# A change to a kernel

A Trainium2 kernel in raw Bass. Each change is traced through the code before it is run; then its result is given, and at the end why.

## The inputs

From the reference program:

~~~python
kernel_name = 'mk_perceiver_d2_seqx_r8_2a135c'
~~~

The reference program's inputs, by name, type and shape:

~~~text
x: float32 [32, 64, 128]
ctx_1024: float32 [32, 1601, 128]
L0_xattn_Wq: float32 [128, 128]
L0_xattn_Wk: float32 [128, 128]
L0_xattn_Wv: float32 [128, 128]
L0_xattn_Wo: float32 [128, 128]
L0_attn_ln_gamma: float32 [128]
L0_attn_ln_beta: float32 [128]
L0_attn_W_in: float32 [512, 128]
L0_attn_conv_w: float32 [256, 1, 4]
L0_attn_conv_b: float32 [256]
L0_attn_W_out: float32 [128, 256]
L0_attn_A: float32 [16, 16]
L0_attn_Bm: float32 [16, 256]
L0_attn_Cm: float32 [16, 256]
L0_ffn_ln1_w: float32 [128]
L0_ffn_ln1_b: float32 [128]
L0_ffn_in_proj_w: float32 [384, 128]
L0_ffn_in_proj_b: float32 [384]
L0_ffn_out_proj_w: float32 [128, 128]
L0_ffn_out_proj_b: float32 [128]
L0_ffn_ln2_w: float32 [128]
L0_ffn_ln2_b: float32 [128]
L0_ffn_router_w: float32 [8, 128]
L0_ffn_w1: float32 [8, 128, 256]
L0_ffn_w2: float32 [8, 256, 128]
L1_xattn_Wq: float32 [128, 128]
L1_xattn_bq: float32 [128]
L1_xattn_Wk: float32 [128, 128]
L1_xattn_bk: float32 [128]
L1_xattn_Wv: float32 [128, 128]
L1_xattn_bv: float32 [128]
L1_xattn_Wo: float32 [128, 128]
L1_xattn_bo: float32 [128]
L1_attn_qkv_w: float32 [384, 128]
L1_attn_proj_w: float32 [128, 128]
L1_attn_proj_b: float32 [128]
L1_attn_slopes: float32 [16]
L1_ffn_norm1_w: float32 [128]
L1_ffn_norm2_w: float32 [128]
L1_ffn_Wq: float32 [128, 128]
L1_ffn_Wdkv: float32 [64, 128]
L1_ffn_Wuk: float32 [128, 64]
L1_ffn_Wuv: float32 [128, 64]
L1_ffn_Wo: float32 [128, 128]
L1_ffn_ln_g: float32 [64]
L1_ffn_ln_b: float32 [64]
L1_ffn_gate_w: float32 [4, 128]
L1_ffn_gate_b: float32 [4]
L1_ffn_W1: float32 [4, 512, 128]
L1_ffn_b1: float32 [4, 512]
L1_ffn_W2: float32 [4, 128, 512]
L1_ffn_b2: float32 [4, 128]
~~~

## The kernel

This version passes the check below. Parts that the changes do not touch are left out, as marked.

~~~python
from contextlib import ExitStack
import numpy as np
import concourse.bass as bass
from concourse import mybir
F32 = mybir.dt.float32
F32R = mybir.dt.float32r
BF16 = mybir.dt.bfloat16
U32 = mybir.dt.uint32
ALU = mybir.AluOpType
ACT = mybir.ActivationFunctionType
AX = mybir.AxisListType
P = 128
B, S, D = 32, 64, 128
T = B * S
H, HD = 16, 8
KEYS = 1601
TILES = T // P
SLOTS = 4
SCALE = float(HD) ** -0.5
NEG = -1.0e30
COLS = ["L0_attn_ln_gamma", "L0_attn_ln_beta", "L0_ffn_ln1_w", "L0_ffn_ln1_b", "L0_ffn_ln2_w", "L0_ffn_ln2_b",
        "L0_ffn_bq", "L0_ffn_bk", "L1_xattn_bq", "L1_xattn_bk", "L1_ffn_norm1_w", "L1_ffn_norm2_w",
        "L1_ffn_ln_g", "L1_ffn_ln_b", "conv_b0", "conv_b1", "L1_xattn_bv", "L0_ffn_bv"]
ROWS = ["L0_ffn_bv", "L0_ffn_out_proj_b", "L1_xattn_bv", "L1_xattn_bo", "L1_attn_proj_b"]
# ... lines 25 to 31 left out
def attention_phase(nc, dr, name, *, x_in, outs, L=S, by_position=False, second_norm=None, gamma=None, beta=None,
# ... lines 33 to 37 left out
    HR = H // 2
# ... lines 39 to 43 left out
    with ExitStack() as st:
        def sb(n, shape, dt=F32):
            return st.enter_context(nc.sbuf_tensor(f"{name}_{n}", shape, dt))
        sems = []
        def sem(n):
            sems.append(nc.alloc_semaphore(f"{name}_{n}"))
            return sems[-1]
        WQK = 4 if rope else 2
        w_in = sb("w_in", [P, WQK + 1, P])
        w_out = sb("w_out", [P, P])
        cols = sb("cols", [P, len(COLS)])
        brow = sb("brow", [1, len(ROWS), P])
        ones = sb("ones", [1, P])
        ident = sb("ident", [P, P])
# ... lines 58 to 60 left out
        head_mask = sb("head_mask", [P, HR])
# ... lines 62 to 71 left out
        bv_wide = sb("bv_wide", [P, P]) if v_bias else None
# ... lines 73 to 76 left out
        c_t = [sb(f"c{s}", [P, P]) for s in per] if ctx is not None else None
# ... lines 78 to 107 left out
        ps = [st.enter_context(nc.psum_tensor(f"{name}_ps{s}", [P, 2, 512], F32)) for s in per]
# ... lines 109 to 113 left out
        bv_spread = sem("bv_spread")
# ... lines 115 to 119 left out
        x_loaded = [sem(f"x_loaded{s}") for s in per]
# ... lines 121 to 125 left out
        h_ready = sem("h_ready")
# ... lines 127 to 142 left out
        q_ready = sem("q_ready")
# ... lines 144 to 162 left out
        loads = [(ident, dr["ident"]), (cols, dr["cols"]), (w_in, dr[w][:, 0:WQK + 1, :]), (w_out, dr[w][:, WQK + 1, :]),
# ... lines 164 to 172 left out
        xv = (tiles_by_position if by_position else tiles_by_batch)(x_in)
# ... lines 174 to 216 left out
        with nc.Block() as block:
# ... lines 218 to 303 left out
            def _(act):
# ... lines 305 to 323 left out
                def copy_turned(i, g):
                    for s in slots_of(g):
                        act.wait_ge(hT_in_psum, count(i, s))
                        src = repeated(ps[s][:, 1, 2 * P:3 * P], hT[s])
# ... lines 328 to 358 left out
                def copy_probs(i, g):
                    for s in slots_of(g):
                        act.wait_ge(probsT_in_psum, count(i, s))
                        nc.scalar.activation(probsT[s][:].rearrange("p g n -> p (g n)"),
                                             ps[s][:].rearrange("p a n -> p (a n)")[:, 0:NG * P], ACT.Copy).then_inc(probsT_ready, 1)
                def copy_att(i, g):
                    for s in slots_of(g):
                        act.wait_ge(attT_in_psum, count(i, s))
                        nc.scalar.activation(attT[s][:], ps[s][:, 0, 2 * P:3 * P], ACT.Copy).then_inc(attT_ready, 1)
# ... lines 368 to 371 left out
            def _(dve):
                def bias_rows():
                    if alibi:
                        dve.wait_ge(weights_loaded, 16 * len(loads))
                        nc.vector.tensor_tensor(bias_full[:].rearrange("p r (h k) -> p (r h) k", h=HR),
                                                dist[:].unsqueeze(1).broadcast_to([P, H, L]),
                                                slopes[:].unsqueeze(2).broadcast_to([P, H, L]), ALU.mult).then_inc(alibi_ready, 1)
# ... lines 379 to 382 left out
                def stats(i, g):
                    for s in slots_of(g):
                        dve.wait_ge(x_loaded[s], (i + 1) * (16 * LOADS))
# ... lines 386 to 391 left out
                def normalise(i, g):
                    dve.wait_ge(rstd_ready, i * GROUPS + g + 1)
                    for s in slots_of(g):
# ... lines 395 to 401 left out
                        nc.vector.tensor_scalar(h[s][:], x_t[s][:], mv[g][:, at, 0:1], rstd[g][:, 0, at:at + 1],
                                                ALU.subtract, ALU.mult).then_inc(h_ready, 1)
# ... lines 404 to 413 left out
                def normalise_latent(i, g):
                    if latent:
                        dve.wait_ge(lat_rstd, i * GROUPS + g + 1)
                        if i == 0 and g == 0:
                            dve.wait_ge(lat_zeroed, SLOTS)
# ... lines 419 to 422 left out
                def split_qkv(i, g):
                    if i == 0 and g == 0:
                        dve.wait_ge(weights_loaded, 16 * len(loads))
                    for s in slots_of(g):
                        dve.wait_ge(qk_in_psum, count(i, s))
                        q_ps, k_ps = ps[s][:, 0, 0:P], ps[s][:, 0, P:2 * P]
                        if rope:
# ... lines 430 to 435 left out
                            nc.vector.tensor_tensor(qT[s][:], qT[s][:], qR[s][:], ALU.add).then_inc(q_ready, 1)
# ... lines 437 to 457 left out
                def finish(i, g):
# ... lines 459 to 472 left out
            def _(pe):
                pe.wait_ge(weights_loaded, 16 * len(loads))
                pe.wait_ge(consts_ready, 6)
                if o_bias:
                    if v_bias:
                        pe.wait_ge(bv_spread, 1)
# ... lines 479 to 481 left out
                def turn(i, g):
                    for s in slots_of(g):
                        pe.wait_ge(hn_ready, count(i, s))
                        nc.tensor.transpose(ps[s][:, 1, 2 * P:3 * P], hn[s][:], ident[:]).then_inc(hT_in_psum, 1)
# ... lines 486 to 490 left out
                def turn_latent(i, g):
                    if latent:
                        for s in slots_of(g):
                            pe.wait_ge(lat_ready, count(i, s))
                            nc.tensor.transpose(ps[s][:, 1, P:2 * P], lat[s][:], ident[:]).then_inc(latT_in_psum, 1)
                def project(i, g):
                    if o_bias and i == 0 and g == 0:
                        pe.wait_ge(bias_ready, 1)
                    for s in slots_of(g):
# ... lines 500 to 505 left out
                        else:
                            if ctx is not None:
                                pe.wait_ge(x_loaded[s], (i + 1) * (16 * LOADS))
# ... lines 509 to 528 left out
                def score_bias(i, g):
# ... lines 530 to 535 left out
                    for s in slots_of(g):
                        pe.wait_ge(v_ready, count(i, s))
                        pe.wait_ge(k_ready, count(i, s))
                        pe.wait_ge(q_ready, count(i, s))
# ... lines 540 to 545 left out
                def scores(i, g):
                    for s in slots_of(g):
                        pe.wait_ge(k_spread, count(i, s))
                        for b in range(NB):
                            for r in range(2):
                                rows = slice(r * 64, (r + 1) * 64)
# ... lines 552 to 569 left out
                def weigh(i, g):
                    if i == 0 and g == 0:
                        pe.wait_ge(v_ones, SLOTS)
# ... lines 573 to 580 left out
                def turn_att(i, g):
                    for s in slots_of(g):
                        pe.wait_ge(att_ready, count(i, s))
                        nc.tensor.transpose(ps[s][:, 0, 2 * P:3 * P], att[s][:], ident[:]).then_inc(attT_in_psum, 1)
# ... lines 585 to 592 left out
def moe_phase(nc, dr, name, *, x_in, base_in, out, E, w1, w2, router, norm, gamma, beta=None, act_func=None,
              b1=None, b2=None, gate_b=None, top=2, by_position=False):
    TC = 4
    CH = TILES // TC
# ... lines 597 to 599 left out
    with ExitStack() as st:
        def sb(n, shape, dt=F32):
            return st.enter_context(nc.sbuf_tensor(f"{name}_{n}", shape, dt))
        sems = []
        def sem(n):
            sems.append(nc.alloc_semaphore(f"{name}_{n}"))
            return sems[-1]
# ... lines 607 to 609 left out
        cols = sb("cols", [P, len(COLS)])
        ident = sb("ident", [P, P])
# ... lines 612 to 618 left out
        ones = sb("ones", [1, P])
# ... lines 620 to 643 left out
        pool_consts = sem("pool_consts")
        x_loaded = sem("x_loaded")
# ... lines 646 to 678 left out
        loads = [(rt_s, dr[router]), (cols, dr["cols"]), (ident, dr["ident"]), (iota, dr["iota"])]
        if b1:
            loads += [(b1_s, dr[b1]), (b2_s, dr[b2]), (gb_s, dr[gate_b])]
        xv = x_in.rearrange("(i t p) d -> i p t d", t=TC, p=P)
# ... lines 683 to 691 left out
        with nc.Block() as block:
            @block.sync
            def _(sp):
                sp.dma_start(xa[:], xv[0]).then_inc(x_loaded, 16)
                for dst, src in loads:
                    sp.dma_start(dst[:], src).then_inc(weights_loaded, 16)
                sp.dma_start(w1_s[:], dr[w1]).then_inc(w1_loaded, 16)
                sp.dma_start(w2_s[:], dr[w2]).then_inc(w2_loaded, 16)
                sp.dma_start(base[:], bv[0]).then_inc(base_loaded, 16)
                def step(i, ahead):
                    if ahead:
                        sp.wait_ge(hn_ready, i * TC + TC)
                        sp.sem_inc(wait_carried, 1)
                        sp.dma_start(xa[:], xv[i + 1]).then_inc(x_loaded, 16)
# ... lines 706 to 717 left out
            def _(pool):
                pool.sem_inc(stored, 1)
                nc.gpsimd.memset(ones[:], 1.0).then_inc(pool_consts, 1)
                if top == 2:
                    nc.gpsimd.memset(euler[:], float(np.e))
                nc.gpsimd.memset(lg[:], -3.0e38).then_inc(pool_consts, 1)
                nc.gpsimd.memset(half[:, 0], -0.5).then_inc(pool_consts, 1)
                nc.gpsimd.memset(half[:, 1], 1e-6 if norm == "rms" else 1e-5).then_inc(pool_consts, 1)
                pool.wait_ge(pool_consts, 4)
# ... lines 727 to 743 left out
            def _(act):
                act.wait_ge(weights_loaded, 16 * len(loads))
# ... lines 746 to 771 left out
            def _(dve):
                dve.sem_inc(y_used, 2)
                dve.wait_ge(weights_loaded, 16 * len(loads))
                dve.wait_ge(pool_consts, 4)
                def norm_tiles(i):
                    dve.wait_ge(x_loaded, i * 16 + 16)
# ... lines 778 to 871 left out
            def _(pe):
                pe.wait_ge(weights_loaded, 16 * len(loads))
                pe.wait_ge(pool_consts, 4)
# ... lines 875 to 908 left out
                if b2:
                    nc.tensor.matmul(y_ps[:, 0, 0, 0:E * P], ones[:], b2_s[:], start=True, stop=True)
                    nc.tensor.matmul(y_ps[:, 0, 1, 0:E], ones[:], gb_s[:], start=True, stop=True).then_inc(rows_in_psum, 1)
# ... lines 912 to 916 left out
def state_space_phase(nc, dr, name, *, x_in, out):
    TC = 4
    CH = TILES // TC
# ... lines 920 to 923 left out
    with ExitStack() as st:
        def sb(n, shape, dt=F32):
            return st.enter_context(nc.sbuf_tensor(f"{name}_{n}", shape, dt))
        sems = []
        def sem(n):
            sems.append(nc.alloc_semaphore(f"{name}_{n}"))
            return sems[-1]
# ... lines 931 to 937 left out
        cols = sb("cols", [P, len(COLS)])
        ident = sb("ident", [P, P])
# ... lines 940 to 965 left out
        pool_consts = sem("pool_consts")
        x_loaded = sem("x_loaded")
# ... lines 968 to 972 left out
        h_ready = sem("h_ready")
# ... lines 974 to 999 left out
        loads = [(w_in[:], dr["ssm_w_in"]), (w_out[:], dr["ssm_w_out"]), (w_b[:], dr["ssm_b"]), (w_c[:], dr["ssm_c"]),
                 (a_pow[:, 0], dr["ssm_a"]), (at_pow[:, 0], dr["ssm_at"]), (taps[:], dr["ssm_taps"]),
                 (cols[:], dr["cols"]), (ident[:], dr["ident"])]
        xv = x_in.rearrange("(i t p) d -> i p t d", t=TC, p=P)
# ... lines 1004 to 1006 left out
        with nc.Block() as block:
            @block.sync
            def _(sp):
                sp.dma_start(x_t[:], xv[0]).then_inc(x_loaded, 16)
                for dst, src in loads:
                    sp.dma_start(dst, src).then_inc(weights_loaded, 16)
                with sp.Fori(1, CH) as i:
                    sp.wait_ge(x_used, i * TC + 1)
                    sp.sem_inc(wait_carried, 1)
                    sp.dma_start(x_t[:], xv[i]).then_inc(x_loaded, 16)
# ... lines 1017 to 1022 left out
            def _(pool):
                nc.gpsimd.memset(half[:, 0], -0.5).then_inc(pool_consts, 1)
                nc.gpsimd.memset(half[:, 1], 1e-5).then_inc(pool_consts, 1)
                pool.wait_ge(pool_consts, 2)
# ... lines 1027 to 1036 left out
            def _(act):
                act.wait_ge(weights_loaded, 16 * len(loads))
# ... lines 1039 to 1057 left out
            def _(dve):
                dve.sem_inc(x_used, 1)
                with dve.Fori(0, CH) as i:
                    dve.wait_ge(x_loaded, i * 16 + 16)
# ... lines 1062 to 1068 left out
                    for t in range(TC):
                        nc.vector.tensor_scalar(h[:, t], x_t[:, t], mv[:, t, 0:1], rstd[:, 1, t:t + 1],
                                                ALU.subtract, ALU.mult).then_inc(h_ready, 1)
                    for t in range(TC):
                        dve.wait_ge(h_ready, i * TC + t + 1)
# ... lines 1074 to 1086 left out
                dve.wait_ge(weights_loaded, 16 * len(loads))
# ... lines 1088 to 1095 left out
                for m, (j, n) in enumerate(work):
                    src = xp[:, n, j].rearrange("p (b t) -> p b t", t=S)
                    dst = conv[:, n, j].rearrange("p (b t) -> p b t", t=S)
# ... lines 1099 to 1120 left out
                def finish(j):
# ... lines 1122 to 1142 left out
            def _(pe):
                pe.sem_inc(hT_in_psum, 1)
                pe.wait_ge(weights_loaded, 16 * len(loads))
# ... lines 1146 to 1191 left out
def cross_attention_phase(nc, dr, name, *, x_in, out):
    TC, CH = 4, 4
    CK = [(c * 400, 400 if c < 3 else KEYS - 1200) for c in range(4)]
    KT = [(t * P, min(P, KEYS - t * P)) for t in range(-(-KEYS // P))]
    NT = len(KT)
    NC = len(CK)
    VG = [KT[g:g + 4] for g in range(0, NT, 4)]
    PAIRS = H // 2
    Q = 2 * S
    VW = 32
    BLOCKS = 4
    BC = H // BLOCKS * S
    PARTS = 3
    MAX_ROW = PARTS * 32
# ... lines 1206 to 1211 stand in the diff
                  A27 S20 V2 A28 A29 S21 S22 A30 S23 V3 A31 O0 S24 S25 M0 P8 P9 P10 P11 P12"""
    ACT_ORDER = """c0 e0 k0 v0 e1 e2 e3 e4 e5 k1 e6 e7 e8 e9 e10 e11 k2 e12 e13 e14 v1 k3 e15 e16 e17 e18 e19 e20 v2 e21 e22
                   e23 e24 v3 e25"""
    DVE_ORDER = """a0 a1 a2 a3 a4 a5 a6 a7 a8 a9 a10 a11 a12 a13 a14 a15 a16 a17 a18 a19 a20 r0 a21 a22 a23 a24 a25 a26 a27 a28
                   a29 a30 a31 y0 m0"""
    PE_STEPS, ACT_STEPS, DVE_STEPS = ([(s[0], int(s[1:])) for s in o.split()] for o in (PE_ORDER, ACT_ORDER, DVE_ORDER))
    NH = 2 * NT
    SLOTS, SCORES, EXPOS = 4, 3, 6
    BEHIND = {u for n, (kind, u) in enumerate(PE_STEPS) if kind == "P" and n < PE_STEPS.index(("P", 0))}
    RING = [s for s in PE_STEPS if s[0] in "AKVDOM"]
    for kind, n, order in (("A", UNITS, PE_STEPS), ("S", NH, PE_STEPS), ("K", NC, PE_STEPS), ("V", NC, PE_STEPS),
                           ("e", NH, ACT_STEPS), ("k", NC, ACT_STEPS), ("v", NC, ACT_STEPS), ("a", UNITS, DVE_STEPS)):
        assert [u for k, u in order if k == kind] == list(range(n))
    with ExitStack() as st:
# ... lines 1226 to 1228 left out
        def sem(n, to=sems):
            to.append(nc.alloc_semaphore(f"{name}_{n}"))
            return to[-1]
        w_kv = sb("w_kv", [P, 2, P])
        cols = sb("cols", [P, len(COLS)])
        ident = sb("ident", [P, P])
        w_o = sb("w_o", [P, 2, 2, P])
        head_mask = sb("head_mask", [P, H])
        q_all = sb("q_all", [P, T])
        q_copies = sb("q_copies", [MAX_ROW, BLOCKS, T])
        x_res = sb("x_res", [P, TILES, P])
        c_t = [sb(f"c{n}", [P, KEYS]) for n in range(2)]
        k_hi = sb("k_hi", [P, KEYS + 1], F32R)
        k_block = [sb(f"k_block{n}", [KR, BLOCKS, KEYS], F32R) for n in range(2)]
        v_t = [sb(f"v{n}", [P, NT, PAIRS, VW]) for n in range(2)]
        ctx = dr["ctxT"]
        c_loaded = [sem(f"c_loaded{n}") for n in range(2)]
        zeroed = sem("zeroed")
        zeroed_next = sem("zeroed_next")
        w_q = sb("w_q", [P, P])
        w_q3 = sb("w_q3", [P, BLOCKS, MAX_ROW])
        bq3 = sb("bq3", [MAX_ROW, BLOCKS])
        bq_scaled = sb("bq_scaled", [P, 1])
        bq3_scaled = sb("bq3_scaled", [MAX_ROW, BLOCKS])
        w_ot = sb("w_ot", [P, P])
        brow = sb("brow", [1, P])
        ones = sb("ones", [1, P])
        half = sb("half", [P, 2, TC])
        bv_wide = sb("bv_wide", [P, P])
        o_bias = sb("o_bias", [P, P])
# ... lines 1259 to 1265 stand in the diff
        o_bias_in_psum = sem("o_bias_in_psum")
        o_bias_ready = sem("o_bias_ready")
        x_loaded = [sem(f"x_loaded{n}") for n in range(CH)]
        stats_ready = sem("stats_ready")
        moments_ready = sem("moments_ready")
        eps_added = sem("eps_added")
        rstd_ready = sem("rstd_ready")
        h_ready = sem("h_ready")
        hT_in_psum = sem("hT_in_psum")
        hT_ready = sem("hT_ready")
        q_in_psum = sem("q_in_psum")
        q_ready = sem("q_ready")
# ... lines 1278 to 1286 stand in the diff
        k_full = sb("k_full", [P, 2, CK[-1][1]])
        k_lo = sb("k_lo", [P, KEYS], F32R)
        q_block = [sb(f"q_block{n}", [KR, BLOCKS * BC], F32R) for n in range(2)]
        q_top = sb("q_top", [MAX_ROW, BLOCKS, S], F32R)
        q_rest = sb("q_rest", [MAX_ROW, BLOCKS, S])
        block_mask = sb("block_mask", [P, H // BLOCKS])
        q_bd_r = [sb(f"q_bd_r{n}", [P, H * S], F32R) for n in range(2)]
        part_max = sb("part_max", [P, PAIRS, NC])
        neg_max = sb("neg_max", [P, PAIRS])
        pair_mask = sb("pair_mask", [PAIRS, PAIRS])
        expo = [sb(f"expo{n}", [P, PAIRS * Q]) for n in range(EXPOS)]
# ... lines 1298 to 1304 left out
        ring = st.enter_context(nc.psum_tensor(f"{name}_ring", [P, SLOTS, 512], F32))
        ps_b = st.enter_context(nc.psum_tensor(f"{name}_ps_b", [P, SCORES, 512], F32))
# ... lines 1307 to 1322 left out
        k_lo_ready = sem("k_lo_ready")
# ... lines 1324 to 1338 left out
        def over_batches(eng, batch):
            batch(0, 0, prep=True, finish=False)
            batch(1, 1, prep=True, finish=True)
            with eng.Fori(1, B // 2 - 1) as i:
                batch(i * 2, 0, prep=True, finish=True)
                batch(i * 2 + 1, 1, prep=True, finish=True)
            batch(B - 2, 0, prep=True, finish=True)
            batch(B - 1, 1, prep=False, finish=True)
        def steps(order, prep, finish):
            for kind, u in order:
                if kind in "SPe" or (prep if kind in "AKVMkvam" else finish):
                    if finish or kind != "P" or u not in BEHIND:
                        yield kind, u
        with nc.Block() as block:
# ... lines 1353 to 1367 stand in the diff
                    sp.sem_inc(wait_carried, 1)
                    sp.dma_start(c_t[par][:], ctx[:, n] if first else ctx[:, bass.ds(n, 1)].rearrange("p a k -> p (a k)")).then_inc(c_loaded[par], 16)
                def spread_keys(n, par, half, first=False):
                    if half == 0 and not first:
# ... lines 1372 to 1374 left out
                    for part, src, ready in ((0, k_hi, k_ready), (2, k_hi, k_ready), (1, k_lo, k_lo_ready)):
                        sp.wait_ge(ready, n * NC + 2 * half + 2)
                        sp.sem_inc(wait_carried, 1)
                        for blk in range(BLOCKS):
                            sp.dma_start(k_block[par][part * 32:(part + 1) * 32, blk, a:a + w].bitcast(F32),
                                         src[blk * 32:(blk + 1) * 32, a:a + w].bitcast(F32)).then_inc(k_loaded[par], 16)
# ... lines 1381 to 1387 left out
                def batch(b, par, prep, finish):
                    if not (isinstance(b, int) and b >= B - 2):
                        load(b + 2, par)
                    if prep:
                        for half in range(2):
                            spread_keys(b + 1, 1 - par, half, isinstance(b, int) and b == 0)
                    if finish:
                        store(b - 1, 1 - par)
                over_batches(sp, batch)
# ... lines 1397 to 1399 left out
            @block.gpsimd
            def _(pool):
                def zero_next():
                    pool.wait_ge(q_spread, 1)
                    nc.gpsimd.memset(v_t[1][:], 0.0).then_inc(zeroed_next, 1)
# ... lines 1405 to 1412 stand in the diff
                    nc.gpsimd.tensor_tensor(rstd[:, 0, at], mv[:, at, 1], half[:, 1], ALU.add).then_inc(eps_added, 1)
                    pool.wait_ge(eps_added, i + 1)
                    nc.gpsimd.tensor_tensor(rstd[:, 1, at], rstd[:, 0, at], half[:, 0], ALU.pow).then_inc(rstd_ready, 1)
                def spread_first(n, par):
                    if isinstance(n, int) and n < 2:
                        pool.wait_ge(q_ready, 1)
                    if not (isinstance(n, int) and n < 2):
                        pool.wait_ge(first_in_psum, (n - 1) * UNITS)
                    qs = q_all[:, n * S:(n + 1) * S] if isinstance(n, int) else q_all[:, bass.ds(n * S, S)]
                    nc.gpsimd.tensor_tensor(q_bd_r[par][:].rearrange("p (h q) -> p h q", h=H),
                                            qs.unsqueeze(1).broadcast_to([P, H, S]),
                                            head_mask[:].unsqueeze(2).broadcast_to([P, H, S]), ALU.mult).then_inc(q_first_spread, 1)
                def spread_q(n, par):
# ... lines 1426 to 1433 left out
                    nc.gpsimd.tensor_tensor(q_rest[64:MAX_ROW], low, q_top[64:MAX_ROW].bitcast(F32), ALU.subtract).then_inc(q_rest_ready, 1)
# ... lines 1435 to 1438 left out
                    spread_part(q_block[par], q_rest[64:MAX_ROW], slice(64, MAX_ROW)).then_inc(q_spread, 1)
                def spread_part(dst, src, rows):
                    hb, n = H // BLOCKS, rows.stop - rows.start
                    return nc.gpsimd.tensor_tensor(dst[rows].rearrange("p (k h q) -> p k h q", k=BLOCKS, h=hb),
                                                   src.unsqueeze(2).broadcast_to([n, BLOCKS, hb, S]),
                                                   block_mask[rows].unsqueeze(1).unsqueeze(3).broadcast_to([n, BLOCKS, hb, S]), ALU.mult)
                def keys_low(n, c):
                    a, w = CK[c]
                    pool.wait_ge(k_full_ready, n * NC + c + 1)
                    nc.gpsimd.tensor_tensor(k_lo[:, a:a + w], k_full[:, c % 2, 0:w], k_hi[:, a:a + w].bitcast(F32),
                                            ALU.subtract).then_inc(k_lo_ready, 1)
                nc.gpsimd.memset(half[:, 0], -0.5).then_inc(pool_consts, 1)
                nc.gpsimd.memset(half[:, 1], 1e-5).then_inc(pool_consts, 1)
                nc.gpsimd.memset(ones[:], 1.0).then_inc(pool_consts, 1)
                nc.gpsimd.memset(v_t[0][:], 0.0).then_inc(zeroed, 1)
# ... lines 1454 to 1459 stand in the diff
                keys_low(0, 0)
                keys_low(0, 1)
                rstd_chunk(2)
                rstd_chunk(3)
                pool.wait_ge(q_weights_loaded, 16 * len(loads))
# ... lines 1465 to 1484 stand in the diff
                    if not prep:
                        return
                    keys_low(b + 1, 0)
                    spread_q(b + 1, 1 - par)
                    pool.wait_ge(q_spread, b + 2)
                    keys_low(b + 1, 1)
                    if not (isinstance(b, int) and b >= B - 2):
                        spread_first(b + 2, par)
                    keys_low(b + 1, 2)
                    keys_low(b + 1, 3)
                over_batches(pool, batch)
            @block.scalar
            def _(act):
                def key_chunk(n, par, c, src):
                    a, w = CK[c]
                    if c == 0 and not (isinstance(n, int) and n == 0):
                        act.wait_ge(k_loaded[1 - par], (n - 2 + par) * (PER_BATCH // 2) + PER_BATCH)
                    act.wait_ge(k_in_psum, n * NC + c + 1)
                    nc.scalar.activation(k_hi[:, a:a + w], src[:, 0:w], ACT.Identity, bias=col("L1_xattn_bk")).then_inc(k_ready, 1)
                    if not (isinstance(n, int) and n * NC + c < 2):
                        act.wait_ge(k_lo_ready, n * NC + c - 1)
                    nc.scalar.activation(k_full[:, c % 2, 0:w], src[:, 0:w], ACT.Identity, bias=col("L1_xattn_bk")).then_inc(k_full_ready, 1)
                def values(n, par, g, src):
                    if isinstance(n, int) and n == 1 and g == 0:
                        act.wait_ge(zeroed_next, 2)
                    if not (isinstance(n, int) and n < 2):
                        act.wait_ge(pv_done, (n - 2) * NT + min(4 * g + 4, NT))
                    act.wait_ge(v_in_psum, n * len(VG) + g + 1)
                    full = [t for t in VG[g] if t[1] == P]
                    for lo, cnt, rows in ((0, len(full), P), (len(full), len(VG[g]) - len(full), VG[g][-1][1])):
                        if cnt:
                            m = nc.scalar.activation(
                                v_t[par][0:rows, 4 * g + lo:4 * g + lo + cnt, :, 0:16].rearrange("p t j n -> p (t j) n"),
                                src[0:rows, lo * P:(lo + cnt) * P].rearrange("p (t n) -> p t n", n=16), ACT.Copy)
                    m.then_inc(v_ready, 1)
# ... lines 1520 to 1530 left out
                def copy_o(b):
                    act.wait_ge(pv_done, (b + 1) * NT)
                    nc.scalar.activation(o_sb[:], ps_o[:, 0:2 * Q], ACT.Copy).then_inc(o_copied, 1)
                def copy_turned(i):
                    act.wait_ge(hT_in_psum, i + 1)
                    if i >= 2:
                        act.wait_ge(q3_in_psum, (i - 1) * BLOCKS)
                    nc.scalar.activation(hT[i % 2], ps_o[:], ACT.Copy).then_inc(hT_ready, 1)
                def copy_queries(i):
                    at = slice(i * TC * P, (i + 1) * TC * P)
                    act.wait_ge(q_in_psum, i + 1)
                    nc.scalar.activation(q_all[:, at], ps_b[:, 0], ACT.Identity, scale=SCALE, bias=bq_scaled[:]).then_inc(q_ready, 1)
                    for blk in range(BLOCKS):
# ... lines 1544 to 1569 stand in the diff
                            exponential(b, u)
                        if kind == "k":
                            key_chunk(b + 1, 1 - par, u, slot("K", u))
                        if kind == "v":
                            values(b + 1, 1 - par, u, slot("V", u))
                        if kind == "c":
                            copy_o(b - 1)
                over_batches(act, batch)
                copy_o(B - 1)
            @block.vector
            def _(dve):
                def statistics(i):
                    dve.wait_ge(x_loaded[i], 16)
                    for t in range(i * TC, (i + 1) * TC):
                        nc.vector.bn_stats(mom[:, t], x_res[:, t]).then_inc(stats_ready, 1)
# ... lines 1585 to 1587 left out
                def normalise_rows(i):
# ... lines 1589 to 1591 left out
                    for t in range(TC):
                        n = i * TC + t
                        nc.vector.tensor_scalar(h[i % 2][:, t * P:(t + 1) * P], x_res[:, n], mv[:, n, 0:1], rstd[:, 1, n:n + 1],
                                                ALU.subtract, ALU.mult).then_inc(h_ready, 1)
# ... lines 1596 to 1602 left out
                def row_max(n, u, src):
                    c, j = divmod(u, PAIRS)
                    dve.wait_ge(first_in_psum, n * UNITS + u + 1)
                    nc.vector.tensor_reduce(part_max[:, j, c:c + 1], src[:, 0:CK[c][1]], AX.X, ALU.max).then_inc(first_max, 1)
# ... lines 1607 to 1617 left out
                def normalise(b, src):
                    dve.wait_ge(den_in_psum, b + 1)
                    nc.vector.reciprocal(r_sb[:], src[:, 0:2 * Q]).then_inc(rden_ready, 1)
                    dve.wait_ge(rden_ready, b + 1)
                    nc.vector.tensor_tensor(o_n[:], o_sb[:], r_sb[:], ALU.mult).then_inc(o_normed, 1)
                def finish_out(b, par, src):
# ... lines 1624 to 1628 left out
                    nc.vector.tensor_tensor(y[half], src[half, 0:P], tile, ALU.add).then_inc(out_ready, 1)
# ... lines 1630 to 1637 left out
                spread_max(0, 0, ring[:, 0])
                def batch(b, par, prep, finish):
                    for kind, u in steps(DVE_STEPS, prep, finish):
                        if kind == "a":
                            row_max(b + 1, u, slot("A", u))
                            if u == UNITS - 1:
                                maxima(b + 1)
                        if kind == "m":
                            spread_max(b + 1, 1 - par, slot("M"))
                        if kind == "r":
# ... lines 1648 to 1655 stand in the diff
                    batch(i * 2, 0, prep=True, finish=True)
                    batch(i * 2 + 1, 1, prep=True, finish=True)
                batch(B - 2, 0, prep=True, finish=True)
                batch(B - 1, 1, prep=False, finish=True)
                normalise(B - 1, ring[:, 0])
                finish_out(B - 1, 1, ring[:, 1])
            @block.tensor
            def _(pe):
                def released(kind, n, u):
                    if kind == "A":
                        pe.wait_ge(first_max, n * UNITS + u + 1)
                    if kind == "K":
                        pe.wait_ge(k_full_ready, n * NC + u + 1)
                    if kind == "V":
                        pe.wait_ge(v_ready, n * len(VG) + u + 1)
                    if kind == "M":
                        pe.wait_ge(max_spread, n + 1)
                    if kind == "D":
                        pe.wait_ge(rden_ready, n + 1)
                    if kind == "O":
                        pe.wait_ge(out_ready, n + 1)
                def wait_for_slot(kind, u, b, prep, finish):
                    at = RING.index((kind, u))
                    there = {s for s in steps(PE_STEPS, prep, finish)}
                    same = [m for m in range(len(RING)) if m % SLOTS == at % SLOTS]
                    here = [m for m in same if m < at and RING[m] in there]
                    if here:
                        k, v = RING[here[-1]]
                        released(k, b - 1 if k in "DO" else b + 1, v)
                    elif not (isinstance(b, int) and b == 0):
                        k, v = RING[same[-1]]
                        if k in "DO" and isinstance(b, int) and b == 1:
                            k, v = RING[[m for m in same if RING[m][0] not in "DO"][-1]]
# ... lines 1689 to 1695 stand in the diff
                    for t, (k0, kn) in enumerate(VG[g]):
                        m = nc.tensor.matmul(dst[0:kn, t * P:(t + 1) * P], c_t[par][:, k0:k0 + kn], w_kv[:, 1],
                                             start=True, stop=True, skip_group_check=True)
                    m.then_inc(v_in_psum, 1)
                def first(n, par, u, dst):
                    c, j = divmod(u, PAIRS)
# ... lines 1702 to 1704 left out
                    if j == 0:
                        pe.wait_ge(k_ready, n * NC + c + 1)
                    w += w % 2
                    nc.tensor.matmul(dst[:, 0:w], q_bd_r[par][:, j * Q:(j + 1) * Q], k_hi[:, a:a + w],
                                     start=True, stop=True).then_inc(first_in_psum, 1)
                def turn_max(n, dst):
                    pe.wait_ge(max_ready, n + 1)
                    nc.tensor.transpose(dst[0:PAIRS, 0:P], neg_max[:], ident[:]).then_inc(max_turned, 1)
                def second(b, par, h):
                    n, half = divmod(h, 2)
# ... lines 1715 to 1721 stand in the diff
                    if h >= SCORES:
                        pe.wait_ge(exp_ready, b * NH + h - SCORES + 1)
                    elif not (isinstance(b, int) and b == 0):
                        pe.wait_ge(exp_ready, (b - 1) * NH + max(m for m in range(NH) if m % SCORES == h) + 1)
                    for blk in (2 * half, 2 * half + 1):
                        m = nc.tensor.matmul(ps_b[0:kn, h % SCORES, blk % 2 * BC:(blk % 2 + 1) * BC], k_block[par][:, blk, k0:k0 + kn],
# ... lines 1728 to 1742 left out
                def denominators(b, dst):
                    pe.wait_ge(o_copied, b + 1)
                    nc.tensor.matmul(dst[:, 0:2 * Q], sel[:], o_sb[:], start=True, stop=True).then_inc(den_in_psum, 1)
                def project(b, par, dst):
                    pe.wait_ge(o_normed, b + 1)
                    for k in range(4):
                        m = nc.tensor.matmul(dst[par * S:(par + 1) * S, 0:P], o_n[:, k * S:(k + 1) * S], w_o[:, k // 2, k % 2],
# ... lines 1750 to 1761 stand in the diff
                    for t in range(TC):
                        pe.wait_ge(h_ready, i * TC + t + 1)
                        m = nc.tensor.transpose(ps_o[:, t * P:(t + 1) * P], h[i % 2][:, t * P:(t + 1) * P], ident[:])
                    m.then_inc(hT_in_psum, 1)
                def queries(i):
                    pe.wait_ge(hT_ready, i + 1)
                    if i:
                        pe.wait_ge(q_ready, i)
                    nc.tensor.matmul(ps_b[:, 0], w_q[:], hT[i % 2], start=True, stop=True).then_inc(q_in_psum, 1)
                def query_copies(i, blk):
# ... lines 1772 to 1795 stand in the diff
                    i, part = divmod(u, 10)
                    if i < CH - 1 and part == 1:
                        turn_rows(i + 1)
                    if i < CH - 1 and part == 4:
                        queries(i + 1)
                    if i < CH - 1 and part > 4 and part < 5 + BLOCKS:
                        query_copies(i + 1, part - 5)
                pe.wait_ge(consts_loaded, 48)
                released("A", 0, UNITS - SLOTS)
# ... lines 1805 to 1812 stand in the diff
                            wait_for_slot(kind, u, b, prep, finish)
                        if kind == "A":
                            first(b + 1, 1 - par, u, slot("A", u))
                        if kind == "K":
                            keys(b + 1, 1 - par, u, slot("K", u))
                        if kind == "V":
                            vals(b + 1, 1 - par, u, slot("V", u))
                        if kind == "M":
                            turn_max(b + 1, slot("M"))
                        if kind == "S":
                            second(b, par, u)
                        if kind == "P" and u in BEHIND:
                            product(b - 1, 1 - par, u)
                        if kind == "P" and u not in BEHIND:
                            product(b, par, u)
                        if kind == "D":
                            denominators(b - 1, slot("D"))
                        if kind == "O":
                            project(b - 1, 1 - par, slot("O"))
# ... lines 1832 to 1838 left out
def build(nc, dr, out):
    def scratch(n):
        return nc.dram_tensor(n, (T, D), F32, kind="Internal").ap()
# ... lines 1842 to 1876 left out
def layout(inputs):
# ... lines 1878 to 1895 left out
    cols = [f["L0_attn_ln_gamma"], f["L0_attn_ln_beta"], f["L0_ffn_ln1_w"], f["L0_ffn_ln1_b"], f["L0_ffn_ln2_w"], f["L0_ffn_ln2_b"],
# ... lines 1897 to 1916 left out
    am, at = np.zeros((128, 128), np.float32), np.zeros((128, 128), np.float32)
# ... lines 1918 to 1926 left out
    a["bq4_copies"] = np.ascontiguousarray(np.tile(f["L1_xattn_bq"].reshape(4, 32).T, (3, 1)))
# ... lines 1928 to 1939 left out
def kernel(**inputs):
# ... lines 1941 to 1944 left out
    dr = {k: nc.dram_tensor(k, v.shape, mybir.dt.from_np(v.dtype), kind="ExternalInput").ap() for k, v in arrays.items()}
# ... lines 1946 to 1949 left out
~~~

## The check

Each version is built for the chip and then run in the instruction-level simulator with its race detector on. The run must end, and the outputs must be finite and agree with the reference within bounds. A version can fail by a data race, a semaphore race, a deadlock, NaN or inf, wrong values, a read of memory that it has not written, or a refusal by the build. The simulator fills memory that was never written with NaN and refuses most reads of bytes that still belong to an earlier tile.

## Change 1, to the kernel above

~~~diff
--- before.py
+++ after.py
@@ -1206,6 +1206,7 @@
     KR = MAX_ROW + PAIRS
     PER_BATCH = 16 * 2 * PARTS * BLOCKS
     HALVES = [(0, 800), (800, KEYS - 800)]
+    C_FIRST = 1024
     UNITS = PAIRS * NC
     PE_ORDER = """S0 K0 V0 S1 A0 A1 S2 S3 A2 A3 K1 S4 A4 S5 A5 A6 S6 P0 P1 S7 A7 S8 A8 A9 S9 A10 S10 A11 S11 A12 S12 K2 S13
                   A13 A14 S14 A15 P2 A16 A17 A18 S15 V1 A19 A20 S16 K3 D0 A21 A22 P3 P4 P5 P6 P7 A23 A24 S17 A25 S18 S19 A26
@@ -1259,7 +1260,11 @@
         mom = sb("mom", [P, TILES, 6])
         mv = sb("mv", [P, TILES, 2])
         rstd = sb("rstd", [P, 2, TILES])
+        c_first_loaded = sem("c_first_loaded")
+        kv_weights_loaded = sem("kv_weights_loaded")
         q_weights_loaded = sem("q_weights_loaded")
+        o_weights_loaded = sem("o_weights_loaded")
+        ones_loaded = sem("ones_loaded")
         pool_consts = sem("pool_consts")
         bv_spread = sem("bv_spread")
         bq_ready = sem("bq_ready")
@@ -1278,9 +1283,10 @@
         q3_in_psum = sem("q3_in_psum")
         q3_ready = sem("q3_ready")
         x_res_ready = sem("x_res_ready")
-        loads = [(w_kv, dr["w_kv4"]), (cols, dr["cols"]), (ident, dr["ident"]), (w_q, dr["w_q4"]), (w_q3, dr["w_q4_copies"]),
-                 (bq3, dr["bq4_copies"]), (w_ot, dr["w_o4"]), (brow, dr["rows"][:, ROWS.index("L1_xattn_bo")]),
-                 (w_o, dr["w_o4_pad"]), (head_mask, dr["head_mask"])]
+        first_loads = [(w_kv, dr["w_kv4"]), (cols, dr["cols"])]
+        loads = [(ident, dr["ident"]), (w_q, dr["w_q4"]), (head_mask, dr["head_mask"]), (w_q3, dr["w_q4_copies"]),
+                 (bq3, dr["bq4_copies"])]
+        late_loads = [(w_ot, dr["w_o4"]), (brow, dr["rows"][:, ROWS.index("L1_xattn_bo")]), (w_o, dr["w_o4_pad"])]
         xv = x_in.rearrange("(i t p) d -> i p t d", t=TC, p=P)
         def col(n):
             return cols[:, COLS.index(n):COLS.index(n) + 1]
@@ -1353,15 +1359,22 @@
             @block.sync
             def _(sp):
                 sp.dma_start(x_res[:, 0:TC], xv[0]).then_inc(x_loaded[0], 16)
-                for dst, src in loads:
-                    sp.dma_start(dst[:], src).then_inc(q_weights_loaded, 16)
-                sp.dma_start(c_t[0][:], ctx[:, 0]).then_inc(c_loaded[0], 16)
-                for i in range(1, CH):
+                sp.dma_start(c_t[0][:, 0:C_FIRST], ctx[:, 0, 0:C_FIRST]).then_inc(c_first_loaded, 16)
+                sp.dma_start(x_res[:, TC:2 * TC], xv[1]).then_inc(x_loaded[1], 16)
+                sp.dma_start(c_t[0][:, C_FIRST:KEYS], ctx[:, 0, C_FIRST:KEYS]).then_inc(c_loaded[0], 16)
+                for i in range(2, CH):
                     sp.dma_start(x_res[:, i * TC:(i + 1) * TC], xv[i]).then_inc(x_loaded[i], 16)
-                sp.dma_start(c_t[1][:], ctx[:, 1]).then_inc(c_loaded[1], 16)
                 sp.dma_start(sel[:], dr["sel"]).then_inc(consts_loaded, 16)
                 sp.dma_start(pair_mask[:], dr["pair_mask"]).then_inc(consts_loaded, 16)
                 sp.dma_start(block_mask[:], dr["block_mask"]).then_inc(consts_loaded, 16)
+                sp.wait_ge(zeroed, 4)
+                for par in range(2):
+                    n = BLOCKS - 1 + par
+                    sp.dma_start(k_block[par][MAX_ROW:KR, BLOCKS - n:BLOCKS].bitcast(F32),
+                                 k_block[0][MAX_ROW:KR, 0:1].bitcast(F32).broadcast_to([PAIRS, n, KEYS])).then_inc(ones_loaded, 16)
+                for dst, src in late_loads:
+                    sp.dma_start(dst[:], src).then_inc(o_weights_loaded, 16)
+                sp.dma_start(c_t[1][:], ctx[:, 1]).then_inc(c_loaded[1], 16)
                 def load(n, par, first=False):
                     if not first:
                         sp.wait_ge(v_in_psum, (n - 1) * len(VG))
@@ -1405,8 +1418,6 @@
                     pool.wait_ge(zeroed_next, 1)
                     nc.gpsimd.memset(v_t[1][:, :, :, 16:17], 1.0).then_inc(zeroed_next, 1)
                     pool.wait_ge(zeroed_next, 2)
-                    nc.gpsimd.memset(k_block[1][MAX_ROW:KR].bitcast(F32), 1.0).then_inc(zeroed_next, 1)
-                    pool.wait_ge(zeroed_next, 3)
                 def rstd_chunk(i):
                     at = slice(i * TC, (i + 1) * TC)
                     pool.wait_ge(moments_ready, (i + 1) * TC)
@@ -1454,6 +1465,9 @@
                 pool.wait_ge(zeroed, 1)
                 nc.gpsimd.memset(v_t[0][:, :, :, 16:17], 1.0).then_inc(zeroed, 1)
                 nc.gpsimd.memset(k_hi[:, KEYS:KEYS + 1].bitcast(F32), 0.0).then_inc(zeroed, 1)
+                pool.wait_ge(zeroed, 3)
+                nc.gpsimd.memset(k_block[0][MAX_ROW:KR, 0].bitcast(F32), 1.0).then_inc(zeroed, 1)
+                pool.wait_ge(zeroed, 4)
                 pool.wait_ge(pool_consts, 3)
                 rstd_chunk(0)
                 rstd_chunk(1)
@@ -1465,20 +1479,17 @@
                 spread_first(0, 0)
                 keys_low(0, 2)
                 keys_low(0, 3)
-                pool.wait_ge(k_lo_ready, NC)
-                nc.gpsimd.memset(k_block[0][MAX_ROW:KR].bitcast(F32), 1.0).then_inc(zeroed, 1)
-                pool.wait_ge(zeroed, 4)
                 pool.wait_ge(consts_loaded, 48)
                 pool.wait_ge(q3_ready, BLOCKS)
                 spread_q(0, 0)
                 pool.wait_ge(q_spread, 1)
                 spread_first(1, 1)
+                zero_next()
+                pool.wait_ge(h_ready, TILES)
                 pool.wait_ge(o_bias_ready, 1)
                 for i in range(CH):
-                    pool.wait_ge(h_ready, (i + 1) * TC)
                     at = x_res[:, i * TC:(i + 1) * TC]
                     nc.gpsimd.tensor_tensor(at, at, o_bias[:].unsqueeze(1).broadcast_to([P, TC, P]), ALU.add).then_inc(x_res_ready, 1)
-                zero_next()
                 pool.wait_ge(q_ready, CH)
                 pool.wait_ge(q3_ready, CH * BLOCKS)
                 def batch(b, par, prep, finish):
@@ -1544,26 +1555,31 @@
                         act.wait_ge(q3_in_psum, i * BLOCKS + blk + 1)
                         nc.scalar.activation(q_copies[:, blk, at], ps_b[0:MAX_ROW, 1 + blk % 2], ACT.Identity, scale=SCALE,
                                              bias=bq3_scaled[:, blk:blk + 1]).then_inc(q3_ready, 1)
+                for dst, src in first_loads:
+                    act.dma_start(dst[:], src).then_inc(kv_weights_loaded, 16)
+                for dst, src in loads:
+                    act.dma_start(dst[:], src).then_inc(q_weights_loaded, 16)
+                act.wait_ge(kv_weights_loaded, 16 * len(first_loads))
                 act.wait_ge(q_weights_loaded, 16 * len(loads))
                 nc.scalar.activation(bv_wide[:], ident[:], ACT.Identity, scale=0.0, bias=col("L1_xattn_bv")).then_inc(bv_spread, 1)
                 nc.scalar.activation(bq_scaled[:], col("L1_xattn_bq"), ACT.Copy, scale=SCALE).then_inc(bq_ready, 1)
                 nc.scalar.activation(bq3_scaled[:], bq3[:], ACT.Copy, scale=SCALE).then_inc(bq_ready, 1)
-                act.wait_ge(o_bias_in_psum, 1)
-                nc.scalar.activation(o_bias[:], ps_b[:, 0, 0:P], ACT.Copy).then_inc(o_bias_ready, 1)
                 act.wait_ge(bq_ready, 2)
                 act.wait_ge(zeroed, 3)
                 for c in range(2):
-                    key_chunk(0, 0, c, ring[:, 0])
-                    values(0, 0, c, ring[:, 1])
+                    key_chunk(0, 0, c, ring[:, 2 * c])
+                    values(0, 0, c, ring[:, 2 * c + 1])
                 copy_turned(0)
                 key_chunk(0, 0, 2, ring[:, 0])
                 values(0, 0, 2, ring[:, 1])
                 copy_queries(0)
-                key_chunk(0, 0, 3, ring[:, 0])
-                values(0, 0, 3, ring[:, 1])
+                key_chunk(0, 0, 3, ring[:, 2])
+                values(0, 0, 3, ring[:, 3])
                 for i in range(1, CH):
                     copy_turned(i)
                     copy_queries(i)
+                act.wait_ge(o_bias_in_psum, 1)
+                nc.scalar.activation(o_bias[:], ps_b[:, 0, 0:P], ACT.Copy).then_inc(o_bias_ready, 1)
                 def batch(b, par, prep, finish):
                     for kind, u in steps(ACT_STEPS, prep, finish):
                         if kind == "e":
@@ -1648,8 +1664,8 @@
                             normalise(b - 1, slot("D"))
                         if kind == "y":
                             finish_out(b - 1, 1 - par, slot("O"))
+                batch(0, 0, prep=True, finish=False)
                 dve.wait_ge(x_res_ready, CH)
-                batch(0, 0, prep=True, finish=False)
                 batch(1, 1, prep=True, finish=True)
                 with dve.Fori(1, B // 2 - 1) as i:
                     pair[0] = i
@@ -1689,7 +1705,7 @@
                         released(k, b - 2 if k in "DO" else b, v)
                 def keys(n, par, c, dst):
                     a, w = CK[c]
-                    if c == 0:
+                    if c == 0 and not (isinstance(n, int) and n == 0):
                         pe.wait_ge(c_loaded[par], (n - par) * 8 + 16)
                     nc.tensor.matmul(dst[:, 0:w], w_kv[:, 0], c_t[par][:, a:a + w], start=True, stop=True).then_inc(k_in_psum, 1)
                 def vals(n, par, g, dst):
@@ -1715,7 +1731,7 @@
                     k0, kn = KT[n]
                     if h == 0:
                         if isinstance(b, int) and b == 1:
-                            pe.wait_ge(zeroed_next, 3)
+                            pe.wait_ge(zeroed_next, 2)
                         pe.wait_ge(q_spread, b + 1)
                         pe.wait_ge(max_spread, b + 1)
                         pe.wait_ge(k_loaded[par], (b - par) * (PER_BATCH // 2) + PER_BATCH)
@@ -1750,12 +1766,14 @@
                                              start=k == 0, stop=k == 3, skip_group_check=True)
                     m.then_inc(out_in_psum, 1)
                 def keys_and_values(c):
-                    if c:
-                        released("K", 0, c - 1)
-                    keys(0, 0, c, ring[:, 0])
-                    if c:
-                        released("V", 0, c - 1)
-                    vals(0, 0, c, ring[:, 1])
+                    if c >= 2:
+                        released("K", 0, c - 2)
+                    if c == 2:
+                        pe.wait_ge(c_loaded[0], 16)
+                    keys(0, 0, c, ring[:, c % 2 * 2])
+                    if c >= 2:
+                        released("V", 0, c - 2)
+                    vals(0, 0, c, ring[:, c % 2 * 2 + 1])
                 def turn_rows(i):
                     if i:
                         pe.wait_ge(hT_ready, i)
@@ -1772,24 +1790,21 @@
                     if i or blk > 1:
                         pe.wait_ge(q3_ready, i * BLOCKS + blk - 1)
                     nc.tensor.matmul(ps_b[0:MAX_ROW, 1 + blk % 2], w_q3[:, blk], hT[i % 2], start=True, stop=True).then_inc(q3_in_psum, 1)
-                pe.wait_ge(q_weights_loaded, 16 * len(loads))
-                pe.wait_ge(pool_consts, 3)
-                pe.wait_ge(bv_spread, 1)
-                nc.tensor.matmul(ps_b[:, 0, 0:P], bv_wide[:], w_ot[:], start=True, stop=False)
-                nc.tensor.matmul(ps_b[:, 0, 0:P], ones[:], brow[:], start=False, stop=True).then_inc(o_bias_in_psum, 1)
+                pe.wait_ge(kv_weights_loaded, 16 * len(first_loads))
+                pe.wait_ge(c_first_loaded, 16)
                 keys_and_values(0)
                 keys_and_values(1)
+                pe.wait_ge(q_weights_loaded, 16 * len(loads))
                 turn_rows(0)
                 keys_and_values(2)
-                pe.wait_ge(o_bias_ready, 1)
                 queries(0)
                 for blk in range(BLOCKS):
                     query_copies(0, blk)
                 keys_and_values(3)
                 pe.wait_ge(zeroed, 3)
                 for u in range(UNITS):
-                    if u < 2:
-                        released("K" if u == 0 else "V", 0, NC - 1)
+                    if u < SLOTS:
+                        released("KV"[u % 2], 0, NC - 2 + u // 2)
                     if u >= SLOTS:
                         released("A", 0, u - SLOTS)
                     first(0, 0, u, ring[:, u % SLOTS])
@@ -1805,8 +1820,15 @@
                 turn_max(0, ring[:, 0])
                 released("M", 0, 0)
                 pe.wait_ge(hT_ready, CH)
+                pe.wait_ge(q_ready, CH)
+                pe.wait_ge(o_weights_loaded, 16 * len(late_loads))
+                pe.wait_ge(pool_consts, 3)
+                pe.wait_ge(bv_spread, 1)
+                nc.tensor.matmul(ps_b[:, 0, 0:P], bv_wide[:], w_ot[:], start=True, stop=False)
+                nc.tensor.matmul(ps_b[:, 0, 0:P], ones[:], brow[:], start=False, stop=True).then_inc(o_bias_in_psum, 1)
                 pe.wait_ge(q3_ready, CH * BLOCKS)
-                pe.wait_ge(zeroed, 4)
+                pe.wait_ge(o_bias_ready, 1)
+                pe.wait_ge(ones_loaded, 32)
                 def batch(b, par, prep, finish):
                     for kind, u in steps(PE_STEPS, prep, finish):
                         if kind in "AKVDOM":
~~~

### Trace

1. Hunks, in order.
 - `C_FIRST = 1024`.
 - Four new semaphores: `c_first_loaded`, `kv_weights_loaded`, `o_weights_loaded`, `ones_loaded`.
 - `loads` splits into `first_loads` (2), `loads` (5) and `late_loads` (3).
 - Sync queue: `c_t[0]` in two parts, `c_t[1]` later, ones rows of `k_block` by two DMAs after `zeroed` 4, late loads.
 - Pool: the `k_block[1]` memset is gone, `k_block[0]` gets block 0 only, `zero_next()` comes earlier, the `x_res` adds wait `h_ready` 16.
 - ScalarE: issues weight DMAs, uses ring slots 0 to 3, copies `o_bias` last.
 - VectorE: waits `x_res_ready` after batch 0.
 - PE: changed first waits, `keys_and_values` on two slot pairs, first-unit releases, bias matmul after the queries, waits `ones_loaded` 32; `zeroed_next` threshold becomes 2.

2. Does each context column arrive before its matmul? `CK` is (0,400), (400,400), (800,400), (1200,401); `VG` groups cover 0..512, 512..1024, 1024..1536, 1536..1601. For c=0 and c=1 the largest column read is 1023, inside `C_FIRST`, behind `pe.wait_ge(c_first_loaded, 16)`. For c=2, keys read 800..1200, behind `pe.wait_ge(c_loaded[0], 16)`. Closed.

3. Does the split upset later counts of `c_loaded[0]`? The first part uses its own semaphore, so the rest gives 16. Batch 2 waits (2-0)*8+16 = 32, that is 16 plus `load(2, 0)`. That load waits `v_in_psum` 4, after the c=3 matmuls, themselves after the first 16. `c_loaded[1]` gets 16 and `keys(1, 1, 0, …)` waits 0*8+16 = 16. No two in-flight DMAs share a count.

4. Weights by reader.
 - `w_kv`: PE waits `kv_weights_loaded` 32.
 - `cols`: ScalarE waits 32 before the first `col(...)`.
 - `ident`, `bq3`: ScalarE waits `q_weights_loaded` 80.
 - `ident`, `w_q`, `w_q3` on PE: the 80 wait stands before `turn_rows(0)`.
 - `head_mask` on Pool: `pool.wait_ge(q_weights_loaded, 16 * len(loads))` precedes `spread_first(0, 0)`.
 - - `w_ot`, `brow`, `w_o`: PE waits `o_weights_loaded` 48 before the bias matmul, and `project` comes only after that.
 - `ones`: `pool_consts` 3. `bv_wide`: `bv_spread` 1.
 Each wait equals the full sum, so the Trainium skill's DMA page, which says only the full increment means the data landed, is satisfied.

5. Ones rows. `KR` = 96 + 8 = 104. Pool sets `k_block[0][96:104, 0]` to 1.0 as `zeroed` increment 4. Sync waits 4. par 0: n = 3, destination blocks 1:4, source block 0 broadcast to [8, 3, 1601]. par 1: n = 4, destination `k_block[1]` blocks 0:4, source shape [8, 4, 1601]. Shapes match. The first DMA writes blocks 1..3 while the second reads block 0: no overlap. The destination names each element once; the source repeats, which the DMA page allows. Key spreading writes rows 0..95 only. PE waits `ones_loaded` 32 before any `second`. Both sides are viewed as F32, so no cast is asked of a hardware queue. A queue could hold the second DMA up or reorder it, but neither reads what the other writes.

6. Could the fourth `zeroed` increment satisfy a wait for 3 early? Pool waits 3 itself before issuing that memset, so 4 comes after 3. ScalarE and PE waiting 3 see all three memsets. Closed.

7. Ring slots in the prologue. PE: c=0 slots 0,1; c=1 slots 2,3; c=2 slots 0,1; c=3 slots 2,3. ScalarE reads `ring[:, 2 * c]` and `2 * c + 1` for c = 0,1, then 0,1 for c=2 and 2,3 for c=3: equal. Reuse: c=2 waits `k_full_ready` 1 and `v_ready` 1; c=3 waits 2 and 2. The full-key copy follows the `k_hi` copy on ScalarE's FIFO queue. Units: u=0 waits K index 2 (count 3), u=1 V 2, u=2 K 3 (count 4), u=3 V 3. These are the last tenants of slots 0..3.

8. Does that prologue cycle? ScalarE order is key/value 0, 1, turned 0, key/value 2, queries 0, key/value 3. PE order is kv 0, kv 1, turn 0, kv 2, queries 0, copies 0, kv 3. Key chunk 2 waits `k_lo_ready` 1 and chunk 3 waits 2; Pool gives both by `keys_low(0, 0)` and `keys_low(0, 1)`, after the moments of row chunks 0 and 1, whose x loads precede the sync wait. Pool's `spread_first(0, 0)` waits `q_ready` 1, given before chunk 3. No cycle.

9. `ps_b` bank 0 with the moved bias. Last query result in bank 0 is read by `copy_queries(3)`, which increments `q_ready` to 4; PE waits `q_ready` 4 before the bias matmul. Banks 1 and 2 may still be read by ScalarE, which are other banks. ScalarE then copies bank 0, and PE waits `o_bias_ready` 1 and `q3_ready` 16 before batch S0 and S1. `queries(0)` no longer follows the bias in the bank, so dropping its wait is sound.

10. Is there a cycle around the late bias? PE reaches it after `released("M", 0, 0)`, which needs VectorE's `spread_max`, before VectorE's batch 0. Pool's `spread_q(0, 0)`, `spread_first(1, 1)` and `zero_next()` all stand before Pool's `o_bias_ready` wait. Pool's `h_ready` 16 needs row chunks 1..3 turned, done by PE inside the unit loop at u = 1, 11, 21. Late loads wait only on `zeroed` 4. VectorE's statistics and normalising order is in omitted lines that the diff leaves alone.

11. `x_res` adds. Pool waits `h_ready` 16, so all sixteen VectorE reads in normalising have completed. VectorE's batch 0 has `finish=False`, so no `y` step; `dve.wait_ge(x_res_ready, CH)` stands before batch 1, where `finish_out(0)` first reads `x_res`. VectorE batch 0 needs Pool's batch 0 keys, which follow the adds, and these need PE's bias, given before PE's batch 0. Closed.

12. `zeroed_next` now ends at 2. `values(1, …)` waits 2 and PE at b=1 waits 2: reachable. The ones rows of `k_block[1]` that the old third increment covered are covered by `ones_loaded`. The removed `pool.wait_ge(k_lo_ready, NC)` guarded only the old memset; `k_lo` rewrites for batch 1 still come after ScalarE's `k_loaded` wait, through `k_full_ready`.

13. Neighbours: `sp.wait_ge(zeroed, 4)` is followed by a DMA without `sem_inc(wait_carried, 1)`. The printed uses of that increment precede loads in looped or parameterised steps. Is the wait lost here? A wait followed by a DMA on the same sequencer holds the issue back, since the sequencer waits before dispatch per the DMA page. Nothing printed makes the increment necessary for a constant wait.

14. Weighing: no fault was found in counts, slots or coverage. The riskiest new access is the broadcast DMA of `k_block[0][96:104, 0:1]`, closed by `sp.wait_ge(zeroed, 4)` before it and `pe.wait_ge(ones_loaded, 32)` after it. The forecast is a pass, with residual doubt in the omitted lines.

Verdict before the run: it passes the check (chance of passing: 86 in 100).

### Result

The version passed the check. It also gave the right result on a Trainium2 chip.

## Why change 1 passed

A near version failed with a data race:

~~~text
RaceCondition: Serialization hazard (Pool instruction with Q7 core 6 writing SBUF partitions 96-111 then Pool instruction with Q7 core 0 writing SBUF partitions 96-111): the earlier instruction is Pool instruction #170 and engine Pool is only synchronized with Pool instructions through #168 when the current instruction issues; two Q7 cores both reading, or both writing, the same 16 SBUF partitions at the same time can corrupt data and hang the Pool engine (seen on trn2 hardware). Make the Pool engine wait for the earlier instruction's completion before it issues the current one.
Earlier instruction:
[cut]
~~~

From that version to this one:

~~~diff
--- before.py
+++ after.py
@@ -1418,4 +1418,5 @@
                     pool.wait_ge(zeroed_next, 1)
                     nc.gpsimd.memset(v_t[1][:, :, :, 16:17], 1.0).then_inc(zeroed_next, 1)
+                    pool.wait_ge(zeroed_next, 2)
                 def rstd_chunk(i):
                     at = slice(i * TC, (i + 1) * TC)
@@ -1465,5 +1466,7 @@
                 nc.gpsimd.memset(v_t[0][:, :, :, 16:17], 1.0).then_inc(zeroed, 1)
                 nc.gpsimd.memset(k_hi[:, KEYS:KEYS + 1].bitcast(F32), 0.0).then_inc(zeroed, 1)
+                pool.wait_ge(zeroed, 3)
                 nc.gpsimd.memset(k_block[0][MAX_ROW:KR, 0].bitcast(F32), 1.0).then_inc(zeroed, 1)
+                pool.wait_ge(zeroed, 4)
                 pool.wait_ge(pool_consts, 3)
                 rstd_chunk(0)
~~~

The most fragile place is Pool's new `nc.gpsimd.memset(k_block[0][MAX_ROW:KR, 0].bitcast(F32), 1.0)`. It starts at partition 96, so Q7 core 0 serves it. The memsets of `v_t[0]` and `k_hi` before it start at partition 0, so core 6 writes their partitions 96-111. The buffers differ, yet two cores write the same 16 partitions. The Trainium skill's GPSIMD page says that consecutive Pool instructions are no barrier between cores. The rule that two writers on one 16-partition group are a hazard comes from the message.

`pool.wait_ge(zeroed, 3)` makes all three earlier memsets complete first. The near version lacked it, and its message has exactly this direction: core 6 writing 96-111, then core 0. The pair is likely the `k_hi` memset and the `k_block[0]` memset, since the message does not name them. `pool.wait_ge(zeroed, 4)` covers the other side, before `rstd_chunk(0)` returns to full-partition work.

In the kernel before the change, `pool.wait_ge(k_lo_ready, NC)` stood before the old `k_block[0]` memset and `pool.wait_ge(zeroed, 4)` after it. The move dropped the first wait, and the new `zeroed` 3 wait takes its place. Data dependencies elsewhere hold through full-count waits on the new DMA semaphores and through the older semaphores that the trace lists, such as `k_full_ready`, `v_ready` and `h_ready`.

The trace in hindsight. The forecast was right. The data side was decided by steps 2 to 11: context columns, weights, ring slots, the late bias and `x_res` each got a closing wait. One sentence of step 10 is false, without effect on the verdict: `h_ready` 16 cannot need row chunk 3 turned, since `turn_rows(3)` itself waits for `h_ready` up to 16; at most the turns of earlier chunks, which free the two `h` buffers, stand before it. The trace missed the risk that broke the near version. Step 6 quoted the wait for `zeroed` 3 only as protection of the semaphore count, and step 12 treated the removed `k_lo_ready` wait without asking about Q7 cores. Step 14 ranked the broadcast DMA as riskiest instead. Step 10 rested partly on left-out lines of statistics and normalising. Step 13 rested on nothing printed requiring `wait_carried`; the pass settles that for the simulator, and one right result on a chip agrees.

To carry over. When a Pool instruction with a nonzero start partition is moved, map its Q7 cores from that start and check that Pool waits for the completion of neighbouring Pool instructions that read the same 16 partitions it reads, or write the same 16 partitions it writes, through another core, even in different buffers.
